# A change to a kernel

A Trainium2 kernel in Tile for eight cores. Each change is traced through the code before it is run; then its result is given, and at the end why.

## The inputs

From the reference program:

~~~python
kernel_name = 'mk_conv_preact_d2_conv_nchw96_8468e6'
~~~

The reference program's inputs, by name, type and shape, before any split over the cores:

~~~text
x: bfloat16 [4, 96, 256, 256]
L0_conv_Wq: bfloat16 [96, 96]
L0_conv_bq: bfloat16 [96]
L0_conv_Wk: bfloat16 [96, 96]
L0_conv_bk: bfloat16 [96]
L0_conv_Wv: bfloat16 [96, 96]
L0_conv_bv: bfloat16 [96]
L0_conv_Wp: bfloat16 [96, 96]
L0_conv_bp: bfloat16 [96]
L0_conv_lepe_w: bfloat16 [96, 1, 3, 3]
L0_conv_lepe_b: bfloat16 [96]
L1_conv_in_proj_w: bfloat16 [192, 96]
L1_conv_conv_w: bfloat16 [96, 1, 3, 3]
L1_conv_conv_b: bfloat16 [96]
L1_conv_x_proj_w: bfloat16 [2, 8, 96]
L1_conv_dt_proj_w: bfloat16 [2, 96, 6]
L1_conv_dt_proj_b: bfloat16 [2, 96]
L1_conv_A_logs: bfloat16 [192, 1]
L1_conv_Ds: bfloat16 [192]
L1_conv_out_norm_w: bfloat16 [96]
L1_conv_out_norm_b: bfloat16 [96]
L1_conv_out_proj_w: bfloat16 [96, 96]
L1_conv_scale_w: bfloat16 [1, 96, 1, 1]
~~~

## The kernel

This version passes the check below.

~~~python
import itertools
import concourse.bass as bass
from concourse import mybir
from concourse.libnrt import ArmIdentity, get_dma_mask_from_physical
from concourse.masks import make_identity
BF = mybir.dt.bfloat16
F32 = mybir.dt.float32
U32 = mybir.dt.uint32
ACT = mybir.ActivationFunctionType
OP = mybir.AluOpType
AX = mybir.AxisListType
ds = bass.ds
C = 96
NB = 16
BW = 2048
NS = 8
SW = 4096
NRES = 0
GROUP = [list(range(8))]
PHYS = {ArmIdentity(k, n=128).logical: k for k in range(128)}
TAPS = [(4, 0, 0)] + [(3 * (a + 1) + (b + 1), a, b) for a in (-1, 0, 1) for b in (-1, 0, 1) if (a, b) != (0, 0)]
def input_shard_spec():
    return {"x": (("core_a", "core_b"), None, "hbm", None)}
def _ap(t):
    return t.ap() if hasattr(t, "ap") and callable(getattr(t, "ap")) else t
def kernel(tc, ins, outs):
    nc = tc.nc
    x, out = ins["x"], outs[0]
    pid = nc.partition_id()
    par = pid % 2
    npar = 1 - par
    base = (pid // 2) * 2
    wp_cm = tc.sbuf_pool(name="wp", bufs=1)
    wp = wp_cm.__enter__()
    xfp = [wp.tile([128, BW], BF, name=f"xf{i}") for i in range(NB)]
    xf = [t[:C, :] for t in xfp]
    xw_loc = [nc.dram_tensor(f"xw_loc{p}", [64, 6144], BF) for p in range(8)]
    xw_all = nc.dram_tensor("xw_all", [8, 8, 64, 6144], BF)
    ctxd = [nc.dram_tensor(f"ctxd{i}", [4, 32, 1536], BF) for i in range(NB)]
    pkd = [nc.dram_tensor(f"pkd{t}", [128, 6], U32) for t in range(4)]
    bcd = [nc.dram_tensor(f"bcd{i}", [8, 512], BF) for i in range(NB)]
    ud = [nc.dram_tensor(f"ud{i}", [C, BW], BF) for i in range(NB)]
    ydd = [nc.dram_tensor(f"ydd{i}", [C, BW], BF) for i in range(NB - NRES)]
    oall = [nc.dram_tensor(f"oall{i}", [8, C, BW], BF) for i in range(NB)]
    sums = wp.tile([C, 2], F32, name="sums")
    ident = wp.tile([128, 128], BF, name="ident")
    Gm = wp.tile([C, C], F32, name="Gm")
    mhalf = wp.tile([C, 1], F32, name="mhalf")
    nc.gpsimd.memset(mhalf[:], -0.5)
    make_identity(nc, ident[:])
    def ld(name, ap, shape, eng=nc.sync):
        t = wp.tile(shape, BF, name=name)
        eng.dma_start(out=t[:], in_=ap)
        return t
    def col(name, key, eng=nc.sync):
        return ld(name, ins[key].rearrange("(c o) -> c o", o=1), [C, 1], eng)
    Wq, Wk, Wv, Wp = (ld(n, ins["L0_conv_" + n][:, :], [C, C], nc.scalar) for n in ("Wq", "Wk", "Wv", "Wp"))
    lepw = ld("lepw", ins["L0_conv_lepe_w"].rearrange("c o a b -> c (o a b)"), [C, 9], nc.scalar)
    bq, bv, bp, lb = (col(n, "L0_conv_" + n, nc.scalar) for n in ("bq", "bv", "bp", "lepe_b"))
    for i in range(NB):
        nc.sync.dma_start(out=xf[i], in_=x[0, :, ds(8 * i + par * (120 - 16 * i), 8), :].rearrange("c h w -> c (h w)"))
    tapw = wp.tile([C, 2, 9], BF, name="tapw")
    nc.sync.dma_start(out=tapw[:, 0, :], in_=ins["L1_conv_conv_w"].rearrange("c o a b -> c (o a b)"))
    Win = ld("Win", ins["L1_conv_in_proj_w"].rearrange("(h o) c -> o h c", h=2), [C, 2, C])
    cb = col("cb", "L1_conv_conv_b")
    Wo = ld("Wo", ins["L1_conv_out_proj_w"][:, :], [C, C])
    onw, onb = col("onw", "L1_conv_out_norm_w"), col("onb", "L1_conv_out_norm_b")
    scw = ld("scw", ins["L1_conv_scale_w"].rearrange("a c b d -> c (a b d)"), [C, 1])
    xp6 = wp.tile([6, 2, C], BF, name="xp6")
    dtT = wp.tile([6, 2, C], BF, name="dtT")
    xpT = wp.tile([C, 2, 2], BF, name="xpT")
    dtb = wp.tile([C, 2], BF, name="dtb")
    alog = wp.tile([C, 2], BF, name="alog")
    dsk = wp.tile([C, 2], BF, name="dsk")
    for d, sel in ((0, par), (1, npar)):
        xpw = ins["L1_conv_x_proj_w"][ds(sel, 1), :, :]
        nc.sync.dma_start(out=xp6[:, d, :], in_=xpw[:, 0:6, :].rearrange("o r c -> (o r) c"))
        nc.sync.dma_start(out=xpT[:, d, :], in_=xpw[:, 6:8, :].rearrange("o r c -> c (o r)"))
        nc.sync.dma_start(out=dtT[:, d, :], in_=ins["L1_conv_dt_proj_w"][ds(sel, 1), :, :].rearrange("o c r -> (o r) c"))
        nc.sync.dma_start(out=dtb[:, d:d + 1], in_=ins["L1_conv_dt_proj_b"][ds(sel, 1), :].rearrange("o c -> c o"))
        nc.sync.dma_start(out=alog[:, d:d + 1], in_=ins["L1_conv_A_logs"][ds(sel * C, C), :])
        nc.sync.dma_start(out=dsk[:, d:d + 1], in_=ins["L1_conv_Ds"][ds(sel * C, C)].rearrange("(c o) -> c o", o=1))
    l0_cm = tc.sbuf_pool(name="l0", bufs=1)
    l0 = l0_cm.__enter__()
    wt = [l0.tile([C, 32, 64], BF, name=f"q{i}") for i in range(NB)]
    dg = [l0.tile([C, 32], BF, name=f"dg{i}") for i in range(NB)]
    pk = [l0.tile([C, 4, 2], U32, name=f"pk{t}") for t in range(4)]
    def load_pk(t):
        for k in range(3):
            nc.sync.dma_start(out=pk[t][32 * k:32 * k + 32, :, :], in_=pkd[t][:, 2 * k:2 * k + 2].rearrange("(b w) f -> w b f", b=4))
    sel3 = l0.tile([C, 32], BF, name="sel3")
    GT = [l0.tile([C, 6144], BF, name=f"G{k}") for k in range(2)]
    ev1 = wp.tile([C, 8, 2], F32, name="ev1")
    def gn_finish(tag, every, ps):
        tot = wp.tile([C, 2], F32, name=f"tot{tag}")
        nc.vector.tensor_tensor(tot[:], every[:, ds(base, 1), :].rearrange("c o f -> c (o f)"), every[:, ds(base + 1, 1), :].rearrange("c o f -> c (o f)"), OP.add)
        nc.tensor.matmul(ps, Gm[:], tot[:], start=True, stop=True)
        me = wp.tile([C, 2], F32, name=f"me{tag}")
        nc.vector.tensor_copy(me[:], ps)
        v = wp.tile([C, 1], F32, name=f"v{tag}")
        nc.vector.tensor_tensor(v[:], me[:, 0:1], me[:, 0:1], OP.mult)
        nc.vector.tensor_tensor(v[:], me[:, 1:2], v[:], OP.subtract)
        nc.vector.tensor_scalar(v[:], v[:], 0.0, 1e-5, OP.max, OP.add)
        rs = wp.tile([C, 1], F32, name=f"rs{tag}")
        nc.gpsimd.tensor_tensor(rs[:], v[:], mhalf[:], OP.pow)
        nb = wp.tile([C, 1], F32, name=f"nb{tag}")
        nc.vector.scalar_tensor_tensor(nb[:], me[:, 0:1], -1.0, rs[:], OP.mult, OP.mult)
        return rs, nb
    with tc.sbuf_pool(name="s2", bufs=1) as s2, tc.psum_pool(name="ps2", bufs=2) as ps2, tc.manual_schedule(
        engines={mybir.EngineType.PE, mybir.EngineType.Activation, mybir.EngineType.DVE}
    ):
        dall = s2.tile([C, 8, 2, 512], BF, name="dall")
        d32 = s2.tile([C, 512], F32, name="d32")
        dsl = s2.tile([C, 2, 512], BF, name="dsl")
        S = s2.tile([128, 4096], F32, name="S")
        mxf = s2.tile([C, 512], BF, name="mxf")
        def small(rows, cols):
            return ps2.tile([C, C], F32, name="w", bufs=1)[:rows, :cols]
        def tr(name, src, pool=wp):
            ps = small(C, C)
            nc.tensor.matmul(ps, src, ident[:C, :C], start=True, stop=True)
            t = pool.tile([C, C], BF, name=name)
            nc.vector.tensor_copy(t[:], ps)
            return t
        def mm(name, lhsT, rhs, shape, scale=1.0, dt=BF):
            ps = small(*shape)
            nc.tensor.matmul(ps, lhsT, rhs, start=True, stop=True)
            t = wp.tile(shape, dt, name=name)
            nc.vector.tensor_scalar(t[:], ps, scale, None, OP.mult)
            return t
        Pg = s2.tile([32, 32, 3], BF, name="Pg")
        nc.vector.tensor_copy(Pg[:], ident[:32, :32].rearrange("p (a o) -> p a o", o=1).to_broadcast([32, 32, 3]))
        pgv = Pg[:].rearrange("p a b -> p (a b)")
        psg = small(C, C)
        nc.tensor.matmul(psg, pgv, pgv, start=True, stop=True)
        nc.vector.tensor_scalar(Gm[:], psg, 1.0 / (3 * 65536.0), None, OP.mult)
        WqT, WkT, WvT = (tr(n + "T", w[:], s2) for n, w in (("Wq", Wq), ("Wk", Wk), ("Wv", Wv)))
        sc = float(C) ** -0.5
        Mqk = mm("Mqk", WqT[:], WkT[:], [C, C], sc)
        bqk = mm("bqk", WkT[:], bq[:], [C, 1], sc, F32)
        Wvp = mm("Wvp", WvT[:], Wp[:], [C, C])
        bsum = s2.tile([C, 1], BF, name="bsum")
        nc.vector.tensor_tensor(bsum[:], bv[:], lb[:], OP.add)
        bout = mm("bout", Wp[:], bsum[:], [C, 1], 1.0, F32)
        nc.vector.tensor_tensor(bout[:], bout[:], bp[:], OP.add)
        lepf = s2.tile([C, 9], F32, name="lepf")
        nc.vector.tensor_copy(lepf[:], lepw[:])
        Lt = wp.tile([C, 9, C], BF, name="Lt")
        for t in range(9):
            nc.gpsimd.tensor_scalar(Lt[:, t, :], Wp[:], lepf[:, t:t + 1], None, OP.mult)
        AB = tuple(range(0, NB, 2)) + (13,)
        ND = NB - len(AB)
        bst = s2.tile([C, ND * 4, 6], F32, name="bst")
        acc = s2.tile([C, len(AB)], F32, name="acc")
        tot = ps2.tile([C, 512], F32, name="Q")
        jd = 0
        for i in range(NB):
            if i in AB:
                j = AB.index(i)
                for k in range(4):
                    nc.tensor.matmul(tot[:], ident[:C, :C], xf[i][:, k * 512:(k + 1) * 512], start=i == 0 and k == 0, stop=i == AB[-2] and k == 3)
                nc.scalar.activation(S[:C, :BW], xf[i], ACT.Square, accum_out=acc[:, j:j + 1])
            else:
                for k in range(4):
                    nc.vector.bn_stats(bst[:, jd * 4 + k, :], xf[i][:, k * 512:(k + 1) * 512])
                jd += 1
        mv = s2.tile([C, 2], F32, name="mv")
        a2 = s2.tile([C, 2], F32, name="a2")
        nc.vector.bn_aggr(mv[:], bst[:])
        nc.vector.tensor_reduce(a2[:, 0:1], tot[:], AX.X, OP.add)
        nc.vector.tensor_reduce(a2[:, 1:2], acc[:], AX.X, OP.add)
        m2 = s2.tile([C, 1], F32, name="m2")
        nc.vector.tensor_tensor(m2[:], mv[:, 0:1], mv[:, 0:1], OP.mult)
        nc.vector.tensor_tensor(mv[:, 1:2], mv[:, 1:2], m2[:], OP.add)
        nc.vector.scalar_tensor_tensor(sums[:], mv[:], float(ND * BW), a2[:], OP.mult, OP.add)
        with tc.collective(replica_groups=GROUP, shared_outs=[ev1[:]], sems=1) as cc:
            inc = cc.remote_dma_broadcast_einops(ev1[:], sums[:], remote_sem=cc.sems[0], repeat="R p f -> S p R f")
            cc.wait_inc(cc.sems[0], inc, acquire=[ev1[:]])
        def maxpool(i):
            xv = xf[i].rearrange("c (r f) -> c r f", r=8)
            m1 = s2.tile([C, 4, 256], BF, name="m1", bufs=2)
            nc.vector.tensor_tensor(m1[:], xv[:, 0:4, :], xv[:, 4:8, :], OP.max)
            nc.vector.tensor_tensor(m1[:, 0:2, :], m1[:, 0:2, :], m1[:, 2:4, :], OP.max)
            nc.vector.tensor_tensor(m1[:, 0, :], m1[:, 0, :], m1[:, 1, :], OP.max)
            nc.vector.tensor_reduce(mxf[:, i * 32:(i + 1) * 32], m1[:, 0, :].rearrange("c (w k) -> c w k", k=8), AX.X, OP.max)
        NM = 2
        for i in range(NM):
            maxpool(i)
        rs1, nb1 = gn_finish("1", ev1, small(C, 2))
        def lepe(i, u, tiles=None):
            xu = wt[i][:, u * 8:(u + 1) * 8, :].rearrange("c w (r k) -> c r w k", r=8)
            L = ps2.tile([C, 8, 8, 8], F32, name="L", bufs=3) if tiles is None else tiles()
            for n, (t, a, b) in enumerate(TAPS):
                ro, rn = max(0, -a), 8 - abs(a)
                ko, kn = max(0, -b), 8 - abs(b)
                nc.tensor.matmul(L[:, ro:ro + rn, :, ko:ko + kn], Lt[:, t, :], xu[:, ro + a:ro + a + rn, :, ko + b:ko + b + kn], start=n == 0, stop=n == 8)
            xs = xf[i].rearrange("c (r f) -> c r f", r=8)[:, :, u * 64:(u + 1) * 64]
            nc.vector.scalar_tensor_tensor(xs, L[:].rearrange("c r w k -> c r (w k)"), bout[:], xs, OP.add, OP.add)
            Q = ps2.tile([C, 512], F32, name="Q") if tiles is None else tiles().rearrange("c a b k -> c (a b k)")
            nc.tensor.matmul(Q[:].rearrange("c (w k) -> c w k", k=64), Mqk[:], wt[i][:, u * 8:(u + 1) * 8, :], start=True, stop=True)
            nc.scalar.activation(wt[i][:, u * 8:(u + 1) * 8, :], Q[:].rearrange("c (w k) -> c w k", k=64), ACT.Identity, bias=bqk[:])
        def similar(t):
            for blk in range(8):
                pp, rh = blk // 2, blk % 2
                ps = ps2.tile([128, 512], F32, name="sps")
                for n, (a, b) in enumerate(((0, 0), (0, 1), (1, 0))):
                    nc.tensor.matmul(ps[:], dsl[:, a, t * 128:(t + 1) * 128], dall[:, :, b, pp * 128 + rh * 64:pp * 128 + rh * 64 + 64], start=n == 0, stop=n == 2)
                nc.scalar.activation(S[:, blk * 512:(blk + 1) * 512], ps[:], ACT.Copy)
        def top(t):
            v8 = s2.tile([128, 8], F32, name="v8", bufs=2)
            i8 = s2.tile([128, 8], U32, name="i8", bufs=2)
            pki = l0.tile([128, 6], U32, name=f"pki{t}")
            nc.vector.max(v8[:], S[:])
            yield
            nc.vector.max_index(i8[:], v8[:], S[:])
            yield
            nm = s2.tile([128, 1], F32, name="nm", bufs=2)
            nc.vector.tensor_scalar(nm[:], v8[:, 0:1], -1.0, None, OP.mult)
            w3 = s2.tile([128, 3], F32, name="w3", bufs=2)
            nc.scalar.activation(w3[:], v8[:, 0:3], ACT.Exp, bias=nm[:])
            ws = s2.tile([128, 1], F32, name="ws", bufs=2)
            nc.vector.tensor_reduce(ws[:], w3[:], AX.X, OP.add)
            nc.vector.reciprocal(ws[:], ws[:])
            nc.vector.tensor_scalar(pki[:, 1:6:2].bitcast(F32), w3[:], ws[:], None, OP.mult)
            nc.vector.tensor_copy(pki[:, 0:6:2], i8[:, 0:3])
            nc.sync.dma_start(out=pkd[t][:, :], in_=pki[:])
            if t == 0:
                load_pk(t)
            yield
        def norm1(i):
            o = wt[i][:].rearrange("c w (r k) -> c r w k", r=8)
            v = xf[i].rearrange("c (r w k) -> c r w k", r=8, k=8)
            if i % 4 == 1 or i == 8:
                nc.scalar.activation(o, v, ACT.Identity, scale=rs1[:], bias=nb1[:])
            else:
                eng = nc.vector if i in (0, 2) else nc.gpsimd
                eng.tensor_scalar(o, v, rs1[:], nb1[:], OP.mult, OP.add)
            nc.sync.dma_start(out=xw_loc[i // 2][(i % 2) * 32:(i % 2) * 32 + 32, :].rearrange("n (c p) -> c n p", c=C), in_=wt[i][:])
        with tc.collective(replica_groups=GROUP, shared_outs=[dall[:], xw_all[:, :, :, :]], sems=9) as cc:
            for i in range(4):
                norm1(i)
            units = iter([(i, u) for i in range(4) for u in range(4)])
            def spread_piece(p):
                inc = cc.remote_dma_broadcast_einops(xw_all[p], xw_loc[p][:, :], remote_sem=cc.sems[1 + p], repeat="R n f -> S R n f")
                cc.wait_inc(cc.sems[1 + p], inc, acquire=[xw_all[p]])
            spread_piece(0)
            for m in range(NM, NB):
                lepe(*next(units))
                if m + 2 < NB:
                    norm1(m + 2)
                maxpool(m)
            nc.vector.tensor_scalar(d32[:], mxf[:], rs1[:], nb1[:], OP.mult, OP.add)
            nc.vector.tensor_copy(dsl[:, 0, :], d32[:])
            nc.vector.tensor_tensor(dsl[:, 1, :], d32[:], dsl[:, 0, :], OP.subtract)
            inc = cc.remote_dma_broadcast_einops(dall[:], dsl[:], remote_sem=cc.sems[0], repeat="R p h f -> S p R h f")
            cc.wait_inc(cc.sems[0], inc, acquire=[dall[:]])
            for p in range(1, 8):
                spread_piece(p)
            for iu in units:
                lepe(*iu)
        taps = s2.tile([C, 9], F32, name="taps")
        nc.vector.tensor_copy(tapw[:, 1, :], tapw[:, 0, ::-1])
        nc.vector.tensor_copy(taps[:], tapw[:, ds(par, 1), :].rearrange("c o t -> c (o t)"))
        Ct = wp.tile([C, 9, C], BF, name="Ct")
        def conv_tap(t):
            tmp = s2.tile([C, C], BF, name="ctmp", bufs=2)
            nc.vector.tensor_scalar(tmp[:], Win[:, 0, :], taps[:, t:t + 1], None, OP.mult)
            ps = small(C, C)
            nc.tensor.matmul(ps, tmp[:], ident[:C, :C], start=True, stop=True)
            nc.vector.tensor_copy(Ct[:, t, :], ps)
        for t in range(9):
            lepe(4 + t // 4, t % 4)
            conv_tap(t)
        WzT = tr("WzT", Win[:, 1, :])
        wos = s2.tile([C, C], BF, name="wos")
        nc.vector.tensor_scalar(wos[:], Wo[:], scw[:], None, OP.mult)
        WoT = tr("WoT", wos[:])
        Wd = [mm(f"Wd{d}", xp6[:, d, :], dtT[:, d, :], [C, C]) for d in range(2)]
        LBC = wp.tile([C, 4 * 8], BF, name="LBC")
        nc.vector.memset(LBC[:], 0.0)
        for q in range(2):
            nc.vector.tensor_copy(LBC[:, q * 4:q * 4 + 9 * 3 + 1:9], xpT[:, 0, q:q + 1].to_broadcast([C, 4]))
        XBC = wp.tile([C, 2, C], BF, name="XBC")
        for q in range(2):
            nc.vector.tensor_copy(XBC[:, q, :], xpT[:, 1, q:q + 1].to_broadcast([C, C]))
        C96 = wp.tile([C, C], BF, name="C96")
        nc.vector.tensor_scalar(C96[:], ident[:C, :C], 96.0, -1.0, OP.mult, OP.add)
        dsum = wp.tile([C, 1], F32, name="dsum")
        nc.vector.tensor_tensor(dsum[:], dsk[:, 0:1], dsk[:, 1:2], OP.add)
        Ev = wp.tile([C, 16], BF, name="Ev")
        nc.vector.memset(Ev[:], 0.0)
        nc.vector.memset(Ev[:, 0:16:5], 1.0)
        Eb = wp.tile([4, 4, C], BF, name="Eb")
        nc.vector.tensor_copy(Eb[:], ident[:4, :4].rearrange("p (a o) -> p a o", o=1).to_broadcast([4, 4, C]))
        negA = wp.tile([C, 2], F32, name="negA")
        nc.scalar.activation(negA[:], alog[:], ACT.Exp)
        nc.vector.tensor_scalar(negA[:], negA[:], -1.0, None, OP.mult)
        cbf = wp.tile([C, 1], F32, name="cbf")
        nc.vector.tensor_copy(cbf[:], cb[:])
        dtbf = wp.tile([C, 2], F32, name="dtbf")
        nc.vector.tensor_copy(dtbf[:], dtb[:])
        onwf = wp.tile([C, 2], F32, name="onwf")
        nc.vector.tensor_copy(onwf[:, 0:1], onw[:])
        nc.vector.tensor_copy(onwf[:, 1:2], onb[:])
        for k in range(3):
            for h in range(2):
                nc.vector.tensor_copy(sel3[32 * k:32 * k + 32, 16 * h:16 * h + 16].rearrange("p (m a) -> p a m", a=2), ident[32 * k:32 * k + 32, 32 * k + 16 * h:32 * k + 16 * h + 16].rearrange("p (a m) -> p a m", a=2))
        for i in range(6, NB - 1):
            steps = iter(())
            if i in (7, 9, 11, 13):
                similar((i - 7) // 2)
                steps = top((i - 7) // 2)
            for u in range(4):
                if (i, u) != (6, 0):
                    lepe(i, u)
                if u != 1:
                    next(steps, None)
    acc2 = wp.tile([C, 6 * NB], F32, name="acc2")
    table = xw_all[:, :, :, :].rearrange("a r n f -> (a r n) f")
    with tc.sbuf_pool(name="s4", bufs=2) as s4, tc.psum_pool(name="ps4", bufs=1) as ps4:
        CS, CT, ST, SG, AV = {}, {}, {}, {}, {}
        def gather(i):
            nc.gpsimd.indirect_dma_start(out=GT[i % 2][:C, :], out_offset=None, in_=table, in_offset=bass.IndirectOffsetOnAxis(ap=pk[i // 4][:, i % 4, 0:1], axis=0))
        def mix(t):
            for i in range(4 * t, 4 * t + 4):
                nc.gpsimd.tensor_scalar(dg[i][:], sel3[:], pk[t][:, i % 4, 1:2].bitcast(F32), None, OP.mult)
        todo = []
        def context(i, n, name="cp", eng=None, load=True):
            g = GT[i % 2]
            ps = ps4.tile([128, 512], F32, name=name)
            for j in range(4):
                nc.tensor.matmul(ps[32 * j:32 * j + 32, :], dg[i][:], g[:, j * 1536 + n * 512:j * 1536 + n * 512 + 512], start=True, stop=True)
            def copy():
                if n == 0:
                    CS[i] = s4.tile([128, 1536], BF, name="cs")
                if eng is None:
                    nc.scalar.activation(CS[i][:, n * 512:(n + 1) * 512], ps[:], ACT.Copy)
                else:
                    eng.tensor_copy(CS[i][:, n * 512:(n + 1) * 512], ps[:])
                if n == 2:
                    store_ctx(i)
                    if load:
                        load_ctx(i)
                    if 2 <= i < NB - 2:
                        todo.append(i + 2)
            return copy
        def store_ctx(i):
            nc.sync.dma_start(out=ctxd[i][:, :, :].rearrange("j w f -> (j w) f"), in_=CS.pop(i)[:])
        def load_ctx(i):
            ctx = s4.tile([C, 32, 64], BF, name="ctx", bufs=3)
            for j in range(4):
                nc.sync.dma_start(out=ctx[24 * j:24 * j + 24, :, :], in_=ctxd[i][j].rearrange("w (c p) -> c w p", p=64))
            CT[i] = ctx
        def scores(u):
            i, w0 = u // 2, (u % 2) * 16
            ctx = CT[i]
            S = ps4.tile([128, 8, 64], F32, name="S", bufs=2)
            for w in range(16):
                g, wi, pa = (w % 8) // 2, w % 2, w // 8
                nc.tensor.matmul(S[wi * 64:wi * 64 + 64, 2 * g + pa, :], wt[i][:, w0 + w, :], ctx[:, w0 + 2 * (w % 8) + w // 8, :], start=True, stop=True)
            ST[u] = [S]
        def centre(u):
            S = ST[u][0]
            mx = s4.tile([128, 8], F32, name="mx")
            nc.vector.tensor_reduce(mx[:], S[:], AX.X, OP.max)
            nc.vector.tensor_tensor(S[:], S[:], mx[:].rearrange("p (a o) -> p a o", o=1).to_broadcast([128, 8, 64]), OP.subtract)
        def expo(u):
            Eb16 = s4.tile([128, 8, 64], BF, name="Eb16", bufs=2)
            nc.scalar.activation(Eb16[:], ST[u][0][:], ACT.Exp)
            ST[u][0] = Eb16
        def values(u):
            ctx, w0 = CT[u // 2], (u % 2) * 16
            V = ps4.tile([128, 2, 512], F32, name="V")
            for m in range(8):
                nc.tensor.matmul(V[:, m // 4, (m % 4) * C:(m % 4) * C + C], ctx[:, w0 + 2 * m:w0 + 2 * m + 2, :].rearrange("c a k -> c (a k)"), Wvp[:], start=True, stop=True)
            vsb = s4.tile([128, 8, C], BF, name="vsb", bufs=4)
            ST[u].append(vsb)
            return lambda: nc.scalar.activation(vsb[:].rearrange("p (a m) c -> p a (m c)", a=2), V[:, :, :4 * C], ACT.Copy)
        def weights(u):
            Eb16 = ST[u][0]
            sm = s4.tile([128, 8], F32, name="sm")
            nc.vector.tensor_reduce(sm[:], Eb16[:], AX.X, OP.add)
            nc.vector.reciprocal(sm[:], sm[:])
            nc.gpsimd.tensor_tensor(Eb16[:], Eb16[:], sm[:].rearrange("p (a o) -> p a o", o=1).to_broadcast([128, 8, 64]), OP.mult)
        def transp(u):
            at = ST[u][0]
            aT = ps4.tile([128, 4, 128], BF, name="aT")
            for g in range(4):
                nc.tensor.transpose(aT[:, g, :], at[:, 2 * g:2 * g + 2, :].rearrange("p a k -> p (a k)"), ident[:])
            aTs = s4.tile([128, 4, 128], BF, name="aTs")
            nc.scalar.activation(aTs[:], aT[:], ACT.Copy)
            ST[u].append(aTs)
        def apply(u):
            i, h2 = u // 2, u % 2
            _, vsb, aTs = ST.pop(u)
            if h2 == 0:
                SG[i] = s4.tile([C, 2, BW], BF, name="sg")
            avs = []
            for q in range(2):
                av = ps4.tile([C, 8, 8, 8], F32, name=f"av{q}")
                for m in range(8):
                    nc.tensor.matmul(av[:, :, m, :], vsb[q * 64:q * 64 + 64, m, :], aTs[q * 64:q * 64 + 64, m // 2, (m % 2) * 64:(m % 2) * 64 + 64], start=True, stop=True)
                avs.append(av)
            AV[u] = avs
        def residual(u):
            i, h2 = u // 2, u % 2
            for q, av in enumerate(AV.pop(u)):
                xv, sv = (z.rearrange("c (r f) -> c r f", r=8)[:, :, h2 * 128 + q * 64:h2 * 128 + q * 64 + 64] for z in (xf[i], SG[i][:, 0, :]))
                nc.vector.scalar_tensor_tensor(sv, av[:].rearrange("c r w k -> c r (w k)"), 1.0, xv, OP.mult, OP.add, accum_out=acc2[:, 2 * u + q:2 * u + q + 1])
        def square(i, q):
            nc.scalar.activation(wt[i][:, 16 * q:16 * q + 16, :].rearrange("c w k -> c (w k)").rearrange("c (r f) -> c r f", r=8), SG[i][:, 0, :].rearrange("c (r f) -> c r f", r=8)[:, :, q * 128:q * 128 + 128], ACT.Square, accum_out=acc2[:, 4 * NB + 2 * i + q:4 * NB + 2 * i + q + 1])
        def reverse(i):
            nc.gpsimd.tensor_copy(SG[i][:, 1, :], SG[i][:, 0, ::-1])
        def restore(i):
            src = SG[i][:, ds(par, 1), :].rearrange("c o f -> c (o f)")
            if i == NB - 1:
                nc.scalar.activation(xf[i][:, BW // 2:], src[:, BW // 2:], ACT.Copy)
                nc.vector.tensor_copy(xf[i][:, :BW // 2], src[:, :BW // 2])
            else:
                nc.gpsimd.tensor_copy(xf[i], src)
        NU = 2 * NB
        with tc.manual_schedule(engines={mybir.EngineType.PE, mybir.EngineType.Activation, mybir.EngineType.DVE, mybir.EngineType.Pool, mybir.EngineType.SP}):
            mix(0)
            for i in range(2):
                gather(i)
            for i in range(2):
                for n, name in enumerate(("cp", "av0", "av1")):
                    context(i, n, name, nc.vector if n == 1 else None, False)()
            for i in range(2):
                load_ctx(i)
            tag = itertools.cycle(("S", "cp"))
            def spare():
                name = next(tag)
                if name == "S":
                    return ps4.tile([128, 8, 64], F32, name="S", bufs=2)[:C].rearrange("c a (w k) -> c a w k", k=8)
                return ps4.tile([128, 512], F32, name="cp")[:C].rearrange("c (a w k) -> c a w k", a=8, k=8)
            for u in range(4):
                lepe(NB - 1, u, spare)
            scores(0)
            vc0 = values(0)
            for i in range(2):
                gate = s4.tile([1, 1], BF, name="gate")
                nc.gpsimd.tensor_copy(gate[:], CT[i][0:1, 0, 0:1])
                gather(i + 2)
            for t in range(1, 4):
                load_pk(t)
            jobs = [(i, n) for i in range(2, NB) for n in range(3)]
            for k in range(-1, NU + 6):
                i, h = k // 2, k % 2
                if 0 < k + 1 < NU:
                    scores(k + 1)
                ca = context(*jobs.pop(0)) if 0 <= k and jobs else None
                if 0 <= k < NU:
                    centre(k)
                    expo(k)
                if 0 <= k - 1 < NU:
                    transp(k - 1)
                if 0 <= k - 3 < NU:
                    residual(k - 3)
                vc = vc0 if k < 0 else values(k + 1) if k + 1 < NU else None
                if ca:
                    ca()
                if vc:
                    vc()
                if 0 <= k and jobs and 3 * (NB - 2) - len(jobs) < 1.5 * k + 3.5:
                    context(*jobs.pop(0))()
                j = (k - 4) // 2
                if 0 <= k - 3 < NU:
                    square((k - 3) // 2, (k - 3) % 2)
                if 0 <= k - 2 < NU:
                    apply(k - 2)
                if 0 <= k < NU:
                    weights(k)
                    if k in (1, 7, 15):
                        mix((k + 1) // 8 + 1)
                    if todo and k >= todo[0] - 2:
                        gather(todo.pop(0))
                if 0 <= j < NB:
                    if k % 2 == 0:
                        reverse(j)
                        if j == NB - 1:
                            restore(j)
                            restore(j - 1)
                            break
                    elif j < NB - 2:
                        restore(j)
    l0_cm.__exit__(None, None, None)
    sums2 = wp.tile([C, 2], F32, name="sums2")
    nc.vector.tensor_reduce(sums2[:, 0:1], acc2[:, :4 * NB], AX.X, OP.add)
    nc.vector.tensor_reduce(sums2[:, 1:2], acc2[:, 4 * NB:], AX.X, OP.add)
    ev2 = wp.tile([C, 8, 2], F32, name="ev2")
    l1_cm = tc.sbuf_pool(name="l1", bufs=1)
    l1 = l1_cm.__enter__()
    hal = l1.tile([C, 8, 256], BF, name="hal")
    with tc.collective(replica_groups=GROUP, shared_outs=[ev2[:], hal[:]], sems=2) as cc:
        inc = cc.remote_dma_broadcast_einops(ev2[:], sums2[:], remote_sem=cc.sems[0], repeat="R p f -> S p R f")
        inc2 = cc.remote_dma_broadcast_einops(hal[:], xf[NB - 1][:, 7 * 256:], remote_sem=cc.sems[1], repeat="R p f -> S p R f")
        cc.wait_inc(cc.sems[0], inc, acquire=[ev2[:]])
        cc.wait_inc(cc.sems[1], inc2, acquire=[hal[:]])
    hrow = l1.tile([C, 256], BF, name="hrow")
    def norm2(o, i):
        nc.vector.tensor_scalar(o, i, rs2[:], nb2[:], OP.mult, OP.add)
    PW = {}
    hfin = wp.tile([C, 1], F32, name="hfin")
    with tc.sbuf_pool(name="a1", bufs=2) as a1, tc.psum_pool(name="pa1", bufs=2) as pa1:
        xnt = [a1.tile([C, 10, 258], BF, name=f"xnt{k}", bufs=1) for k in range(3)]
        us, xns, dl, e1 = {}, {}, {}, {}
        hp = [None]
        def norm(i):
            xn = xnt[i % 3]
            xns[i] = xn
            with tc.high_priority():
                if i > 0:
                    norm2(xn[:, 0, 1:257], xf[i - 1][:, 7 * 256:])
                norm2(xn[:, 9, 1:257], xf[i + 1][:, 0:256] if i < NB - 1 else hrow[:])
                norm2(xn[:, 1:9, 1:257], xf[i].rearrange("c (r f) -> c r f", r=8))
            us[i] = a1.tile([C, BW], BF, name="u", bufs=4)
        def conv(i, b, between=(), after=0):
            xn = xns[i]
            U = pa1.tile([C, 1024], F32, name="U", bufs=3)
            between = list(between)
            for hf in range(2):
                r0 = 4 * b + 2 * hf
                for n, (t, a, bb) in enumerate(TAPS):
                    nc.tensor.matmul(U[:, hf * 512:hf * 512 + 512].rearrange("c (r f) -> c r f", r=2), Ct[:, t, :], xn[:, r0 + 1 + a:r0 + 3 + a, 1 + bb:257 + bb], start=n == 0, stop=n == 8)
                    if between and 9 * hf + n >= after:
                        between.pop(0)()
            return lambda: nc.scalar.activation(us[i][:, b * 1024:(b + 1) * 1024], U[:], ACT.Silu, bias=cbf[:])
        def rows(i):
            u = us[i]
            bcp = pa1.tile([8, 512], F32, name="D")
            for j in range(4):
                nc.tensor.matmul(bcp[:], LBC[:, j * 8:(j + 1) * 8], u[:, j * 512:(j + 1) * 512], start=j == 0, stop=j == 3)
            bcs = a1.tile([8, 512], BF, name="bcs", bufs=1)
            nc.scalar.activation(bcs[:], bcp[:], ACT.Copy)
            nc.scalar.dma_start(out=bcd[i][:, :], in_=bcs[:])
            nc.sync.dma_start(out=ud[i][:, :], in_=u[:])
        def delta(i, b, hf):
            u = us[i]
            if hf == 0:
                dl[i, b] = a1.tile([C, 1024], BF, name="dl", bufs=5)
            t = dl[i, b]
            o = b * 1024 + hf * 512
            D = pa1.tile([C, 512], F32, name="D")
            nc.tensor.matmul(D[:], Wd[0][:], u[:, o:o + 512], start=True, stop=True)
            nc.scalar.activation(t[:, hf * 512:hf * 512 + 512], D[:], ACT.Softplus, bias=dtbf[:, 0:1])
            if hf == 1:
                e = a1.tile([C, 1024], BF, name="e0", bufs=4)
                nc.gpsimd.tensor_tensor(e[:], t[:], u[:, b * 1024:(b + 1) * 1024], OP.mult)
                e1[i, b] = e
        def scan0(i, b):
            sl = slice(b * 1024, (b + 1) * 1024)
            bt = []
            for q in range(2):
                t = a1.tile([C, 1024], BF, name=f"bc{q}", bufs=3)
                nc.sync.dma_start(out=t[:], in_=bcd[i][q * 4 + 2 * b:q * 4 + 2 * b + 2, :].rearrange("(o j) n -> o (j n)", o=1).to_broadcast([C, 1024]))
                bt.append(t)
            dA = l1.tile([C, 1024], F32, name="dA", bufs=4)
            nc.scalar.activation(dA[:], dl[i, b][:], ACT.Exp, scale=negA[:, 0:1])
            e0 = e1[i, b]
            nc.vector.tensor_tensor(e0[:], e0[:], bt[0][:], OP.mult)
            h = ring_xz[1][:C, :1024] if (i, b) == (NB - 1, 1) else a1.tile([C, 1024], BF, name="h")
            nc.vector.tensor_tensor_scan(h[:, :], dA[:], e0[:], 0.0 if hp[0] is None else hp[0][:, 1023:1024], OP.mult, OP.add)
            hp[0] = h
            def finish():
                y, ysl = (ylast[:C, :], sl) if i == NB - 1 else (a1.tile([C, 1024], BF, name="ysp", bufs=5), slice(0, 1024))
                t0 = bt[1]
                nc.vector.tensor_tensor(t0[:], h[:, :], bt[1][:], OP.mult)
                nc.vector.scalar_tensor_tensor(y[:, ysl], us[i][:, sl], dsum[:], t0[:], OP.mult, OP.add)
                if i < NB - 1:
                    pend.append(lambda: nc.sync.dma_start(out=ydd[i][:, sl], in_=y[:, ysl]))
            return finish
        pend = []
        def flush():
            for w in pend:
                w()
            pend.clear()
        idle = [lambda: nc.gpsimd.tensor_copy(hrow[:], hal[:, ds(base + npar, 1), ::-1].rearrange("c o f -> c (o f)"))]
        for name, w, m, nr in (("pWz", WzT[:], C, C), ("pWd", Wd[1][:], C, C), ("pX0", XBC[:, 0, :], C, C), ("pX1", XBC[:, 1, :], C, C), ("p96", C96[:], C, C), ("pWo", WoT[:], C, C), ("pEv", Ev[:], 16, C), ("pEb", Eb[:].rearrange("p a c -> p (a c)"), 4 * C, 4)):
            t = l1.tile([128, m], BF, name=name)
            idle.append(lambda t=t: nc.gpsimd.memset(t[:], 0.0))
            if name == "pWo":
                idle.append(lambda t=t: nc.gpsimd.tensor_scalar(t[:C, :], WoT[:], onwf[:, 0:1], None, OP.mult))
            else:
                idle.append(lambda t=t, w=w, nr=nr: nc.gpsimd.tensor_copy(t[:nr, :], w))
            PW[name] = t
        WoB = l1.tile([C, C], BF, name="WoB")
        idle.append(lambda: nc.gpsimd.tensor_scalar(WoB[:], WoT[:], onwf[:, 1:2], None, OP.mult))
        ring_u = [l1.tile([128, BW], BF, name=f"u{k}") for k in range(2)]
        ylast = l1.tile([128, BW], BF, name="ylast")
        ring_xz = [l1.tile([128, BW], BF, name=f"xz{k}") for k in range(2)]
        idle += [(lambda t=t: nc.gpsimd.memset(t[C:, :], 0.0)) for t in ring_u + [ylast] + ring_xz + xfp[::-1]]
        with tc.manual_schedule(engines={mybir.EngineType.DVE}):
            rs2, nb2 = gn_finish("2", ev2, pa1.tile([C, 512], F32, name="D")[:, 0:2])
            for k in range(3):
                nc.vector.memset(xnt[k][:, :, 0:258:257], 0.0)
            nc.vector.memset(xnt[0][:, 0, :], 0.0)
            norm(0)
            norm(1)
        with tc.manual_schedule(engines={mybir.EngineType.PE, mybir.EngineType.Activation, mybir.EngineType.Pool, mybir.EngineType.SP}):
            def second(chunks):
                P = [(i, b) for i in chunks for b in range(2)]
                return P, [(lambda i=i, b=b, hf=hf: delta(i, b, hf)) for i, b in P for hf in range(2)]
            for s in range(NS):
                P, work = second((2 * s - 2, 2 * s - 1) if s else ())
                c0 = conv(2 * s, 0, work, 5)
                c1 = conv(2 * s, 1)
                c2 = conv(2 * s + 1, 0) if s < NS - 1 else None
                for n, (i, b) in enumerate(P):
                    old, pend[:] = (pend[:], []) if n == 0 else ([], pend)
                    scan0(i, b)()
                    for w in old:
                        w()
                c0()
                c1()
                if c2:
                    c2()
                for _ in range(6 if s else 0):
                    if idle:
                        idle.pop(0)()
                if s + 1 < NS:
                    norm(2 * s + 2)
                rows(2 * s)
                if s < NS - 1:
                    conv(2 * s + 1, 1)()
                    norm(2 * s + 3)
                    rows(2 * s + 1)
            P, work = second((NB - 2,))
            c2 = conv(NB - 1, 0)
            c3 = conv(NB - 1, 1, work)
            c2()
            c3()
            flush()
            f0 = scan0(*P[0])
            rows(NB - 1)
            f1 = scan0(*P[1])
            f0()
            f1()
            old, pend[:] = pend[:], []
            P, work = second((NB - 1,))
            for w in work:
                w()
            f2 = scan0(*P[0])
            f3 = scan0(*P[1])
            for n in range(2):
                nc.sync.dma_start(out=ring_u[n][:C, :], in_=ud[NB - 1 - n][:, :])
            for w in old:
                w()
        nc.vector.tensor_copy(hfin[:], hp[0][:, 1023:1024])
        for w in idle:
            w()
        hev = wp.tile([C, 8, 1], F32, name="hev")
        with tc.collective(replica_groups=GROUP, shared_outs=[hev[:]], sems=1) as cc:
            inc = cc.remote_dma_broadcast_einops(hev[:], hfin[:], remote_sem=cc.sems[0], repeat="R p f -> S p R f")
            cc.wait_inc(cc.sems[0], inc, acquire=[hev[:]])
        f2()
        f3()
    pWz, pWd, pB, pC, p96, pWo, pEv, pEb = PW.values()
    hin0 = wp.tile([C, 1], F32, name="hin0")
    nc.vector.tensor_copy(hin0[:], hev[:, ds(base + npar, 1), :].rearrange("c o f -> c (o f)"))
    with tc.sbuf_pool(name="b1", bufs=2) as b1, tc.psum_pool(name="pb1", bufs=2) as pb1, tc.collective(
        replica_groups=GROUP, shared_outs=[o[:, :, :] for o in oall], sems=NB
    ) as cc:
        zero = []
        def ring(name, n, cols, rows=C, first=()):
            ts = [b1.tile([128, cols], BF, name=f"{name}{k}", bufs=1) for k in range(n)]
            zero.extend((lambda t=t: nc.sync.dma_start(out=t[C:, :], in_=ylast[C:, :cols])) if rows == C else (lambda t=t: nc.gpsimd.memset(t[:], 0.0)) for t in ts)
            return itertools.cycle([*first, *ts])
        ru, rx = ring("un", 1, BW, C, ring_u), itertools.cycle(ring_xz)
        NY = 7
        rh, ryl, rsq, rrr, ryc = (ring(*a) for a in (("h", 3, 1024), ("yl", NY - 1, BW, C, [ylast]), ("sq", 5, 512), ("rr", 2, 512, 4), ("yc", 2, BW)))
        eps4 = b1.tile([4, 1], F32, name="eps4", bufs=1)
        nc.vector.memset(eps4[:], 1e-5)
        L, Z, DL, T1, YC, RR, OO = {}, {}, {}, {}, {}, {}, {}
        hb = [hin0, 0]
        VS, YD = {}, {}
        def load(i):
            u = next(ru)
            if i < NB - 2:
                nc.sync.dma_start(out=u[:C, :], in_=ud[i][:, :])
            L[i] = [u, None, None]
        def loadx(i):
            L[i][2] = next(rx)
            norm2(L[i][2][:C, :], xf[i])
        def loady(i):
            y = next(ryl)
            if i < NB - 1:
                nc.sync.dma_start(out=y[:C, :], in_=ydd[i][:, :])
            YD[i] = y
        def gate_mm(i, j):
            p = pb1.tile([C, 512], F32, name="zd", bufs=3)
            nc.tensor.matmul(p[:], pWz[:], L[i][2][:, j * 512:(j + 1) * 512], start=True, stop=True)
            return p
        def gate(i, ps):
            Z[i] = b1.tile([C, BW], BF, name="sz", bufs=3)
            for j in range(4):
                p = ps[j] if j < len(ps) else gate_mm(i, j)
                nc.scalar.activation(Z[i][:, j * 512:(j + 1) * 512], p[:], ACT.Silu)
        def delta1(i):
            u = L[i][0]
            def block(b, hf):
                if hf == 0:
                    DL[i, b] = (l1.tile([C, 1024], BF, name="dl1", bufs=3), l1.tile([C, 1024], BF, name="e1", bufs=4))
                d, e = DL[i, b]
                o = b * 1024 + hf * 512
                p = pb1.tile([C, 512], F32, name="zd", bufs=3)
                nc.tensor.matmul(p[:], pWd[:], u[:, o:o + 512], start=True, stop=True)
                nc.scalar.activation(d[:, hf * 512:hf * 512 + 512], p[:], ACT.Softplus, bias=dtbf[:, 1:2])
                if hf == 1:
                    nc.gpsimd.tensor_tensor(e[:], d[:], u[:C, b * 1024:(b + 1) * 1024], OP.mult)
            return [lambda b=b, hf=hf: block(b, hf) for b in (1, 0) for hf in range(2)]
        def decay(i):
            nc.scalar.preload_act_table_set("natural_log_exp_and_others")
            for b in (1, 0):
                dA = l1.tile([C, 1024], F32, name="dA", bufs=4)
                nc.scalar.activation(dA[:], DL[i, b][0][:], ACT.Exp, scale=negA[:, 1:2])
                DL[i, b] += (dA,)
        def spread(q, i, j):
            p = pb1.tile([C, 512], F32, name="bc")
            nc.tensor.matmul(p[:], (pB, pC)[q][:], L[i][0][:, j * 512:(j + 1) * 512], start=True, stop=True)
            return p
        def spread2(i, b):
            return [spread(0, i, 2 * b + hf) for hf in range(2)]
        def scan(i, b, ps):
            _, e, dA = DL.pop((i, b))
            for hf in range(2):
                nc.vector.tensor_tensor(e[:, hf * 512:hf * 512 + 512], e[:, hf * 512:hf * 512 + 512], ps[hf][:], OP.mult)
            h = next(rh)
            nc.vector.tensor_tensor_scan(h[:C, ::-1], dA[:, ::-1], e[:, ::-1], hb[0][:, 0:1], OP.mult, OP.add)
            hn = b1.tile([C, 1], F32, name="hn")
            nc.vector.tensor_copy(hn[:], h[:C, 0:1])
            hb[0] = hn
            T1[i, b] = h
        def spread_c(i, b):
            return [spread(1, i, 2 * b + hf) for hf in range(2)]
        def readout(i, b, ps):
            h = T1[i, b]
            for hf in range(2):
                nc.vector.tensor_tensor(h[:C, hf * 512:hf * 512 + 512], h[:C, hf * 512:hf * 512 + 512], ps[hf][:], OP.mult)
        def center(i):
            y = YD[i]
            yc = next(ryc)
            YC[i] = yc
            var = pb1.tile([4, 512], F32, name="var", bufs=1)
            sqs = []
            def vsum(j):
                nc.tensor.matmul(var[:], pEv[:, j * 4:j * 4 + 4], sqs[j][:], start=j == 0, stop=j == 3)
            for j in range(4):
                b, hf = j // 2, j % 2
                sl = slice(j * 512, (j + 1) * 512)
                Y = pb1.tile([C, 512], F32, name="zd", bufs=3)
                nc.tensor.matmul(Y[:], p96[:], y[:, sl], start=True, stop=False)
                nc.tensor.matmul(Y[:], p96[:], T1[i, b][:, hf * 512:hf * 512 + 512], start=False, stop=True)
                nc.scalar.activation(yc[:C, sl], Y[:], ACT.Copy, scale=1.0 / C)
                sq = next(rsq)
                nc.gpsimd.tensor_tensor(sq[:C, :], yc[:C, sl], yc[:C, sl], OP.mult)
                sqs.append(sq)
            return vsum, var
        def rstd(i, vsum, var):
            for j in range(4):
                vsum(j)
            vs = b1.tile([4, 512], F32, name="vs", bufs=1)
            nc.scalar.activation(vs[:], var[:], ACT.Ln, scale=1.0 / C, bias=eps4[:])
            rr = next(rrr)
            nc.scalar.activation(rr[:4, :], vs[:], ACT.Exp, scale=-0.5)
            RR[i] = rr
        def project(i):
            yc, z = YC[i], Z[i]
            oo = b1.tile([C, BW], BF, name="oo", bufs=2)
            OO[i] = oo
            nc.vector.tensor_tensor(yc[:C, :], yc[:C, :], z[:], OP.mult)
            def scale(j):
                sl = slice(j * 512, (j + 1) * 512)
                R = pb1.tile([C, 512], F32, name="bc")
                nc.tensor.matmul(R[:], pEb[:, j * C:(j + 1) * C], RR[i][:], start=True, stop=True)
                nc.vector.tensor_tensor(yc[:C, sl], yc[:C, sl], R[:], OP.mult)
            def out_block(j):
                sl = slice(j * 512, (j + 1) * 512)
                O = pb1.tile([C, 512], F32, name="O")
                nc.tensor.matmul(O[:], ident[:, :C], xfp[i][:, sl], start=True, stop=False)
                nc.tensor.matmul(O[:], WoB[:], z[:, sl], start=False, stop=False)
                nc.tensor.matmul(O[:], pWo[:], yc[:, sl], start=False, stop=True)
                return lambda: nc.scalar.activation(oo[:, sl], O[:], ACT.Copy)
            return scale, out_block
        def send(i):
            oo = OO[i]
            orv = b1.tile([C, BW], BF, name="orv", bufs=1)
            nc.gpsimd.tensor_copy(orv[:], oo[:, ::-1])
            nc.sync.dma_start(out=out[0, :, 8 * i:8 * i + 8, :].rearrange("c h w -> c (h w)"), in_=oo[:])
            for arm in tc.SwitchCoreId([mybir.EngineType.Pool], n=128):
                r = arm.logical % 8
                root = PHYS[arm.logical - r]
                if r:
                    to = ArmIdentity(root, n=128).pa
                    cc.remote_dma(oall[i][r], (oo, orv)[r % 2][:], remote_sem=cc.sems[i], pid=to.pnc, routing_id=to.rid, dma_engine_mask=get_dma_mask_from_physical(int(arm), root))
                else:
                    if i == NB - 1:
                        cc.wait_entry_barrier(synchronizes=[oall[i][:, :, :]])
                    n = sum(bin(get_dma_mask_from_physical(PHYS[arm.logical + q], root)).count("1") for q in range(1, 8))
                    cc.wait_inc(cc.sems[i], n, acquire=[oall[i][:, :, :]])
        def store(i):
            for arm in tc.SwitchCoreId([mybir.EngineType.SP], n=128):
                if arm.logical % 8 == 0:
                    for R_ in range(1, 8):
                        b_, hf = R_ // 2, R_ % 2
                        r0 = 8 * i if hf == 0 else 128 + 8 * (NB - 1 - i)
                        nc.sync.dma_start(out=out[b_, :, r0:r0 + 8, :].rearrange("c h w -> c (h w)"), in_=oall[i][R_])
        with tc.manual_schedule(engines={mybir.EngineType.PE, mybir.EngineType.Activation, mybir.EngineType.DVE}):
            for i in (NB - 1, NB - 2, NB - 3):
                load(i)
            loadx(NB - 1)
            loadx(NB - 2)
            for i in (NB - 1, NB - 2):
                for w in delta1(i):
                    w()
                decay(i)
            for n, z in enumerate(zero):
                z()
                if n >= 4 and n - 4 < NY:
                    loady(NB - 1 - (n - 4))
            PR = {}
            for k in range(NB + 3):
                i0, i1, i2, i3 = (NB - 1 - (k - d) if 0 <= k - d < NB else None for d in range(4))
                if i0 is not None:
                    scan(i0, 1, spread2(i0, 1))
                if i1 is not None:
                    VS[i1] = center(i1)
                if i0 is not None:
                    scan(i0, 0, spread2(i0, 0))
                if 0 < k < NB - 1:
                    for w in delta1(NB - 2 - k):
                        w()
                    decay(NB - 2 - k)
                ob = PR[i2][1] if i2 is not None else None
                oc = [ob(0), ob(1)] if ob else []
                if i0 is not None:
                    readout(i0, 1, spread_c(i0, 1))
                if i1 is not None:
                    if not 0 < k < NB - 1:
                        nc.scalar.preload_act_table_set("natural_log_exp_and_others")
                    rstd(i1, *VS[i1])
                gp = []
                if i0 is not None:
                    gp = [gate_mm(i0, j) for j in range(3)]
                    readout(i0, 0, spread_c(i0, 0))
                for c in oc:
                    c()
                scale = None
                if i1 is not None:
                    PR[i1] = project(i1)
                    scale = PR[i1][0]
                for j in range(4):
                    if scale:
                        scale(j)
                    if ob and j < 2:
                        copy = ob(2 + j)
                        if i0 is not None and j == 0:
                            nc.scalar.preload_act_table_set("silu_and_others")
                        copy()
                if i0 is not None:
                    gate(i0, gp)
                if 1 <= k < NB - NY + 1:
                    loady(NB - NY - k)
                if 1 <= k < NB - 2:
                    load(NB - 3 - k)
                if k < NB - 2:
                    loadx(NB - 3 - k)
                if i2 is not None:
                    send(i2)
                if i3 is not None:
                    store(i3)
    l1_cm.__exit__(None, None, None)
    wp_cm.__exit__(None, None, None)
~~~

## The check

Each version is built for the chip and then run in the instruction-level simulator with its race detector on. The run must end, and the outputs must be finite and agree with the reference within bounds. A version can fail by a data race, a semaphore race, a deadlock, NaN or inf, wrong values, a read of memory that it has not written, or a refusal by the build. The simulator fills memory that was never written with NaN and refuses most reads of bytes that still belong to an earlier tile. Tile gives a tile its slot at its first write; tiles of one tag take their slots in the order in which the code first writes them, while other ready work may be reordered; a deadlock over slots is found when the kernel is built. The race detector takes semaphore waits and drains, with what follows from them, as order. Queue order serves between TensorE's matmuls and transposes, except in the row-tile case below; on another engine it does not order a compute instruction's write after an earlier compute instruction's read, whatever the distance. It also counts as data races, when nothing orders them, two engines on one PSUM bank and 32-partition quadrant, reads included; two matmuls from different row tiles of one tiling mode into one bank and quadrant; and two Pool instructions in which different Q7 cores both read or both write the same 16 partitions, the cores being counted from each operand's start partition. A wait on an engine's compute instruction covers its earlier compute instructions. Most reads of SBUF or PSUM bytes last written under another tensor's name are refused, padding included.

## Change 1, to the kernel above

~~~diff
--- before.py
+++ after.py
@@ -555,7 +555,7 @@
                 t = a1.tile([C, 1024], BF, name=f"bc{q}", bufs=3)
                 nc.sync.dma_start(out=t[:], in_=bcd[i][q * 4 + 2 * b:q * 4 + 2 * b + 2, :].rearrange("(o j) n -> o (j n)", o=1).to_broadcast([C, 1024]))
                 bt.append(t)
-            dA = l1.tile([C, 1024], F32, name="dA", bufs=4)
+            dA = l1.tile([C, 1024], F32, name="dA", bufs=3)
             nc.scalar.activation(dA[:], dl[i, b][:], ACT.Exp, scale=negA[:, 0:1])
             e0 = e1[i, b]
             nc.vector.tensor_tensor(e0[:], e0[:], bt[0][:], OP.mult)
@@ -667,7 +667,7 @@
             zero.extend((lambda t=t: nc.sync.dma_start(out=t[C:, :], in_=ylast[C:, :cols])) if rows == C else (lambda t=t: nc.gpsimd.memset(t[:], 0.0)) for t in ts)
             return itertools.cycle([*first, *ts])
         ru, rx = ring("un", 1, BW, C, ring_u), itertools.cycle(ring_xz)
-        NY = 7
+        NY = 9
         rh, ryl, rsq, rrr, ryc = (ring(*a) for a in (("h", 3, 1024), ("yl", NY - 1, BW, C, [ylast]), ("sq", 5, 512), ("rr", 2, 512, 4), ("yc", 2, BW)))
         eps4 = b1.tile([4, 1], F32, name="eps4", bufs=1)
         nc.vector.memset(eps4[:], 1e-5)
@@ -700,7 +700,7 @@
             u = L[i][0]
             def block(b, hf):
                 if hf == 0:
-                    DL[i, b] = (l1.tile([C, 1024], BF, name="dl1", bufs=3), l1.tile([C, 1024], BF, name="e1", bufs=4))
+                    DL[i, b] = (l1.tile([C, 1024], BF, name="dl1", bufs=2), l1.tile([C, 1024], BF, name="e1", bufs=4))
                 d, e = DL[i, b]
                 o = b * 1024 + hf * 512
                 p = pb1.tile([C, 512], F32, name="zd", bufs=3)
@@ -712,7 +712,7 @@
         def decay(i):
             nc.scalar.preload_act_table_set("natural_log_exp_and_others")
             for b in (1, 0):
-                dA = l1.tile([C, 1024], F32, name="dA", bufs=4)
+                dA = l1.tile([C, 1024], F32, name="dA", bufs=3)
                 nc.scalar.activation(dA[:], DL[i, b][0][:], ACT.Exp, scale=negA[:, 1:2])
                 DL[i, b] += (dA,)
         def spread(q, i, j):
~~~

### Trace

1. Hunks, in order.
   - `scan0`: tag `dA` in pool `l1`, 4 slots to 3 (4096 B each).
   - `NY = 7` to 9: ring `yl` in `b1` grows from 6 to 8 tiles of 4096 B. The start loop and `loady` bounds move with it.
   - `delta1`: tag `dl1` in `l1`, 3 slots to 2 (2048 B each).
   - `decay`: the same `dA` tag, 4 to 3.
   No semaphore or PSUM tag changes.

2. Space in the last phase grows by 8192 - 4096 - 2048 = 2048 B. Sum with 32 B rounding:
   - `wp`: 65536 for `xf`, about 10528 for the rest (`Lt` and `Ct` 3456, `Eb` 768, weights and small columns), 76064 in all.
   - `l1`: `hal` 4096, `hrow` 512, PW 1952, `WoB` 192, `ring_u` 8192, `ylast` 4096, `ring_xz` 8192, `dA` 12288, `dl1` 4096, `e1` 8192, so 51808.
   - `b1`: un 4096, h 6144, yl 32768, sq 5120, rr 2048, yc 8192, eps4 32, sz 12288, hn 64, vs 2048, oo 8192, orv 4096, so 85088.
   Total 212960. The Trainium skill (SBUF) gives 224 KiB less 16 KiB of scratch, 212992. It fits by 32 B. As a cross-check, the attention phase is `wp` 76064 + `l0` 91456 + `s4` 45248 = 212768, already near the same limit. Tight, but within it.

3. `NY` indices. `zero` holds un at 0, h at 1–3, yl at 4–11, then sq 5, rr 2, yc 2: 21 entries. `loady(NB - 1 - (n - 4))` runs for n = 4..12, chunks 15..7. At n = 4 it takes `ylast`, with no DMA; at n = 5 it takes yl0, zeroed at n = 4; at n = 12 it takes yl7, zeroed at n = 11. In the main loop `1 <= k < 8` loads `7 - k`: chunk 6 at k = 1, chunk 0 at k = 7. All 16 chunks are loaded once.

4. Does the reload at k = 1 overwrite live data? The cycle has nine tiles, so chunk 6 goes to `ylast`, whose chunk 15 is read by `center(15)` earlier in the same trip. At k = 7 chunk 0 takes the tile of chunk 9, read by `center(9)` at k = 7. Zero DMAs read only `ylast[C:]`, loads write `[:C]`, so they are disjoint. Both halves of yl6 and yl7 are written before `p96` reads 128 partitions.

5. `dA` in `scan0`. With four scans per trip, the fourth `Exp` waits for the first scan to free its slot. That scan needs `e1[i, b]` (Softplus earlier on ScalarE, multiply on Pool), `bt` (loads issued earlier) and the previous `h`. The c0 Silu comes after the Exps, but conv c0, c1, c2 take three `U` slots freed by earlier Silus, so these convs and the norms do not wait on it. In the tail, Exp of (15,1) waits only for scan (14,0), while `finish` calls f2 and f3 do not touch `dA`. No cycle.

6. `dA` at the start of the last phase: `decay(15)` takes two slots, `decay(14)` writes (14,1) into the third, and (14,0) needs the slot of (15,1). Its reader, `scan(15, 1, ...)`, stands later in the code, at k = 0. Is this a cycle? ScalarE stalls at that Exp. PE's preceding `delta1(14)` matmuls need only Softplus reads that come before it on ScalarE. Then `spread2(15, 1)` writes two free `bc` tiles from `ring_u`. DVE has `loadx` work and then the scan, which needs `hin0`, the Pool product `e`, dA (15,1) and an h ring tile padded by DMA. None needs a later ScalarE instruction. The scan ends, the slot frees, the Exp goes on.

7. A middle trip: at k = 1 both scans of chunk 14 precede `decay(13)`, which needs two slots of three. At k = 13 `decay(1)` follows the scans of chunk 2; the last decay is chunk 0 at k = 14. At most two are live.

8. `dl1` with two slots: Softplus of (14,1) waits for Exp and Pool product of (15,1). Exp is earlier on ScalarE; the product needs `e1`, four slots, all free of later work. At k = 3 Softplus of (11,1) needs the product of (12,1). If `send(15)` stood ahead of it on Pool, its `wait_inc` would wait for peers' chunk-15 sends, which do not depend on the root's later work. At the start `e` of (14,0) takes the fourth `e1` slot. It closes as well.

9. Forecast: no fault is established. The riskiest access is the Exp of (14,0) into the slot of (15,1); `scan(i0, 1, spread2(i0, 1))` at k = 0 frees it with no later ScalarE work. The residual risk is the 32 B space margin and the builder's handling of that early write.

Verdict before the run: it passes the check (chance of passing: 80 in 100).

### Result

The version was refused by the build.

~~~text
ValueError: Not enough space for pool "b1" with 83.09375 kb per partition, max_allocated=0 in MemoryType.SB. There was 82.96875 kb per partition left
Pool allocated at kernel.py:747
~~~

## Trying a fix

The build lays out `b1` at 83.09375 kb, 85088 B, and has 82.96875 kb, 84960 B, left: 128 B short. Recounted, `wp` holds 76064 B and `l1` 51808 B, so the build places `b1` within 212832 B, not the 212992 B of step 2; what takes the other 160 B is not printed. `NY = 9` sets it off: two more `yl` tiles add 8192 B, while `dA` and `dl1` return only 6144 B. A repair that keeps all three new sizes must free 128 B beside these tags. Ring `sq` has five tiles of 1024 B, but `center` takes four per chunk, and `rstd` reads all four in the same trip, before the next `center`. Four tiles suffice, which keeps the nine `yl` tiles and both smaller tags.

~~~diff
--- before.py
+++ after.py
@@ -669,5 +669,5 @@
         ru, rx = ring("un", 1, BW, C, ring_u), itertools.cycle(ring_xz)
         NY = 9
-        rh, ryl, rsq, rrr, ryc = (ring(*a) for a in (("h", 3, 1024), ("yl", NY - 1, BW, C, [ylast]), ("sq", 5, 512), ("rr", 2, 512, 4), ("yc", 2, BW)))
+        rh, ryl, rsq, rrr, ryc = (ring(*a) for a in (("h", 3, 1024), ("yl", NY - 1, BW, C, [ylast]), ("sq", 4, 512), ("rr", 2, 512, 4), ("yc", 2, BW)))
         eps4 = b1.tile([4, 1], F32, name="eps4", bufs=1)
         nc.vector.memset(eps4[:], 1e-5)
~~~

`b1` falls to 84064 B, 896 B under the 84960 B left. `zero` then has 20 entries, and `loady` still runs for n = 4 to 12. The first `sq` product of a chunk now waits for `vsum(0)` of the chunk before, which stands earlier on PE, so no cycle follows. The remaining risk is in what the refusal hid: three `dA` and two `dl1` slots at the start of the last phase, where the waits close by count. Chance of passing: 84 in 100.

The patched version was refused by the build.

~~~text
(TensorCopy: I-4697)Source Kernel "test_kernel:timed_kernel"File "kernel.py",line 578 [INTERNAL_ERROR] [NCC_IBIR243] Access pattern out of bounds. Pattern: [[2048,96],[-1,256]] - Please open a support ticket at https:/issues/new. You may also be able to obtain more information using the 'XLA_IR_DEBUG' and 'XLA_HLO_DEBUG' environment variables.
~~~

### A second try, on top of the first

The first patch did its work: the space refusal is gone, and a fault that it hid shows. The new message names line 578, a TensorCopy with pattern `[[2048,96],[-1,256]]`. Row 2048 is `hal`'s 8 * 256 elements, and `[-1,256]` is its `::-1`, so this is the first entry of `idle`, the copy into `hrow`. It alone joins a register-held start, `ds(base + npar, 1)`, with a step of -1. Such a run is in bounds only if its start counts at least 255 elements in. Likely the build judges that start without its full offset, and the layout moved by `dA` and `dl1` brings this out; the message prints neither. A repair can separate the two: select forward into a small tile, as `restore` does, then reverse at a fixed start.

~~~diff
--- before.py
+++ after.py
@@ -576,5 +576,7 @@
                 w()
             pend.clear()
-        idle = [lambda: nc.gpsimd.tensor_copy(hrow[:], hal[:, ds(base + npar, 1), ::-1].rearrange("c o f -> c (o f)"))]
+        hsel = a1.tile([C, 256], BF, name="hsel", bufs=1)
+        idle = [lambda: nc.gpsimd.tensor_copy(hsel[:], hal[:, ds(base + npar, 1), :].rearrange("c o f -> c (o f)"))]
+        idle.append(lambda: nc.gpsimd.tensor_copy(hrow[:], hsel[:, ::-1]))
         for name, w, m, nr in (("pWz", WzT[:], C, C), ("pWd", Wd[1][:], C, C), ("pX0", XBC[:, 0, :], C, C), ("pX1", XBC[:, 1, :], C, C), ("p96", C96[:], C, C), ("pWo", WoT[:], C, C), ("pEv", Ev[:], 16, C), ("pEb", Eb[:].rearrange("p a c -> p (a c)"), 4 * C, 4)):
             t = l1.tile([128, m], BF, name=name)
~~~

The register-held read now steps forward from its row's start, the form of `restore`, and the reversed read has a fixed start inside `hsel`. `hsel` adds 512 B to `a1`, where several KiB are free, and nothing to `b1`. `idle` grows from 39 to 40 entries against 42 pops, and `hrow` is still written long before `norm(15)`. The doubt is that the message does not print what moved the bound, so another layout fault may follow. Chance of passing: 66 in 100.

The patched version passed the check.

The pass confirms that `b1` fits with four `sq` tiles; the patched version was not run on a chip. The space fault is cured with `NY = 9` and both smaller tags kept; one spare `sq` tile is given up. The two patched versions differ only in the `hsel` hunk, so that hunk removes the second refusal. It gives `hrow` the same values and, as the reversed read of `hal` is in bounds by the code, it only quiets the build there; it adds one Pool copy. That "the layout moved by `dA` and `dl1` brings this out" is a guess at the build's behaviour, which no run established.

## Why change 1 failed

A pool must fit in what the pools still open leave per partition; the first message gives that rule. Before the change `wp`, `l1` and `b1` total 210912 B, which left room. The second rule is that an access must stay inside its tensor. By the code the reversed `hal` read does: `base + npar` lies in 0 to 7. The same line builds in the unchanged kernel, so the code shows no wrong access there, and why the build objected is not established.

On a chip. The build refuses this version, so no program exists and nothing reaches a chip.

The trace in hindsight. Step 2 went wrong at "It fits by 32 B". Its pool sums recount correctly. The limit was the unchecked part: 208 KiB was taken as free to the last byte, though the Trainium skill (SBUF) gives it only as approximate.

The cross-check did not support it. The attention phase, 212768 B, shows only that a total of that size builds; the changed version needs 192 B more than that. A 32 B margin resting on an approximate figure deserved a much lower chance of passing. Step 9 did name the margin as the residual risk, but weighed it too lightly.

Steps 3 to 8 do not bear on the space refusal. Step 3's 21 `zero` entries become 20 in the patched version, which passed the check. Step 8 is wrong on one point: `cc.wait_inc` by default only declares the count and holds no engine, so the `wait_inc` of a `send(15)` ahead on Pool would not make Pool wait there for the peers' sends. This core's later accesses of the acquired buffer wait, and the step's conclusion stands without that argument.

No step looks at the reversed `hal` read that the second message names. The change does not edit that line, and nothing in the trace gave a reason to expect a refusal there.

To carry over. When a change moves slots between pools and the new total lies within a few hundred bytes of the nominal 208 KiB, compare it with the largest total that a passing phase proves, here 212768 B. A total above that is unproved, because the build can have slightly less left than the nominal figure.
